# A change to a kernel

A Trainium2 kernel in raw Bass. Each change is traced through the code before it is run; then its result is given, and at the end why.

## The inputs

From the reference program:

~~~python
kernel_name = 'mk_xattn_seq_d2_seqx_r8_6285d1'
~~~

The reference program's inputs, by name, type and shape:

~~~text
x: float32 [4, 256, 512]
ctx_4096: float32 [4, 1601, 512]
fside_BxSxS_0: float32 [4, 256, 256]
~~~

## The kernel

This version passes the check below.

~~~python
import concourse.bass as bass
from concourse import mybir
from contextlib import ExitStack
def knn_blocks_kernel(nc: bass.Bass, x: bass.AP, ctx_4096: bass.AP, fside: bass.AP, out: bass.AP):
    fp32 = mybir.dt.float32
    fp32r = mybir.dt.float32r
    bf16 = mybir.dt.bfloat16
    ALU = mybir.AluOpType
    ACT = mybir.ActivationFunctionType
    P = 128
    B, C, N = x.shape
    POINT_DIM = ctx_4096.shape[1]
    BLOCKS = fside.shape[0]
    LAYERS = 2 * BLOCKS
    K = 8
    SLOPE = 0.01
    CH = C // P
    NB = N // P
    KT = POINT_DIM // P
    KREST = POINT_DIM - KT * P
    TAKEN = -3.4028234663852886e38
    CHUNKS = [range(0, 4), range(4, 8), range(8, KT + 1)]
    LOADS = [(0, 1, 0), (1, 1, 0), (2, 2, 0), (4, 4, 1), (8, 4, 2), (KT, 1, 2)]
    assert KT == 12 and NB == 4 and CH == 2 and K == 8
    es = ExitStack()
    with es:
        def sb(name, shape, dt):
            return es.enter_context(nc.sbuf_tensor(name, shape, dt))
        def sem(name):
            return es.enter_context(nc.semaphore(name))
        points = sb("points", [P, KT + 1, N], fp32)
        gram = sb("gram", [P, NB, N], fp32)
        dist = sb("dist", [P, NB, N], fp32)
        half_diag = sb("half_diag", [P, N], fp32)
        half_sq = sb("half_sq", [P, NB], fp32)
        top8 = sb("top8", [P, NB, K], fp32)
        marked = sb("marked", [P, NB, N], fp32)
        nbr = sb("nbr", [P, NB, N], bf16)
        adj = sb("adj", [P, B, NB, N], fp32r)
        ident = sb("ident", [P, P], fp32)
        ident_b = sb("ident_b", [P, P], bf16)
        ones = sb("ones", [P, P], fp32)
        eye_wide = sb("eye_wide", [P, 2 * N - P], fp32)
        w_raw = sb("w_raw", [P, BLOCKS, CH, C], fp32)
        w_t = sb("w_t", [P, BLOCKS, CH, C], fp32)
        state = sb("state", [P, B, CH, N], fp32)
        relu = sb("relu", [P, B, CH, N], fp32)
        y_hi = sb("y_hi", [P, 2, NB, C], fp32r)
        y_lo = sb("y_lo", [P, 2, NB, C], fp32r)
        bank = [es.enter_context(nc.psum_tensor(f"bank{i}", [P, N], fp32)) for i in range(8)]
        SQ_BANK, LOW_BANKS, TR_BANKS = 4, (5, 4), (4, 5)
        Y_BANKS = ((0, 1), (2, 3))
        OUT_BANKS = ((6, 7), (4, 5))
        FIRST_OUT_BANKS = ((6, 7), (6, 7))
        points_in = [sem(f"points_in_{n}") for n in range(len(LOADS))]
        w_in = sem("w_in")
        x_in = [sem(f"x_in_{b}") for b in range(B)]
        stored = sem("stored")
        eye_zeroed = sem("eye_zeroed")
        consts_ready = sem("consts_ready")
        w_turned = sem("w_turned")
        w_ready = sem("w_ready")
        chunk_used = sem("chunk_used")
        gram_done = sem("gram_done")
        gram_copied = sem("gram_copied")
        diag_ready = sem("diag_ready")
        sq_row_ready = sem("sq_row_ready")
        dist_ready = sem("dist_ready")
        low_turned = sem("low_turned")
        low_copied = sem("low_copied")
        marked_ready = sem("marked_ready")
        nbr_ready = sem("nbr_ready")
        nbr_turned = sem("nbr_turned")
        adj_ready = sem("adj_ready")
        relu_ready = sem("relu_ready")
        y_done = sem("y_done")
        y_hi_ready = sem("y_hi_ready")
        y_lo_ready = sem("y_lo_ready")
        out_done = sem("out_done")
        state_ready = sem("state_ready")
        block = es.enter_context(nc.Block())
        @block.sync
        def _(sp):
            def load_points(b, n):
                first, tiles, _ = LOADS[n]
                if first < KT:
                    src = ctx_4096[b, 0:KT * P, :].rearrange("(p t) c -> p t c", t=KT)[:, first:first + tiles, :]
                    dst = points[:, first:first + tiles, :]
                else:
                    src = ctx_4096[b, KT * P:POINT_DIM, :]
                    dst = points[0:KREST, KT, :]
                sp.dma_start(dst, src).then_inc(points_in[n], 16)
            for n in range(len(LOADS)):
                load_points(0, n)
            sp.dma_start(w_raw[:, :, :, :], fside.rearrange("l (h p) i -> p l h i", p=P)).then_inc(w_in, 16)
            for b in range(B):
                sp.dma_start(state[:, b, :, :], x[b, :, :].rearrange("(h p) n -> p h n", p=P)).then_inc(x_in[b], 16)
            with sp.Fori(1, B) as b:
                for n, (_, _, chunk) in enumerate(LOADS):
                    if chunk < 2:
                        sp.wait_ge(chunk_used, b * 2 - 1 + chunk)
                    else:
                        sp.wait_ge(gram_done, b * NB)
                    load_points(b, n)
            for b in range(B):
                for h in range(CH):
                    sp.wait_ge(state_ready, 2 * (B * (LAYERS - 1) + b) + h + 1)
                    sp.dma_start(out[b, h * P:(h + 1) * P, :], state[:, b, h, :]).then_inc(stored, 16)
            sp.wait_ge(stored, 16 * B * CH)
        @block.gpsimd
        def _(pool):
            pool.memset(ones[:, :], 1.0).then_inc(consts_ready, 1)
            pool.memset(ident[:, :], 0.0).then_inc(eye_zeroed, 1)
            pool.memset(ident_b[:, :], 0.0).then_inc(eye_zeroed, 1)
            pool.memset(eye_wide[:, :], 0.0).then_inc(eye_zeroed, 1)
            pool.wait_ge(eye_zeroed, 3)
            for tile in (ident[:, :], ident_b[:, :], eye_wide[:, N - P:N]):
                pool.affine_select(out=tile, in_=tile, compare_op=ALU.not_equal, fill=1.0, base=0,
                                   pattern=[[-1, P]], channel_multiplier=1).then_inc(consts_ready, 1)
        @block.tensor
        def _(pe):
            def gram_rows(b, chunk, i, first_batch=False):
                for t in CHUNKS[chunk]:
                    rows = P if t < KT else KREST
                    if i == 0:
                        for n, (first, _, _) in enumerate(LOADS):
                            if first == t:
                                pe.wait_ge(points_in[n], 16 * (b + 1))
                    if t == 0 and not first_batch:
                        pe.wait_ge(gram_copied, (b - 1) * NB + i + 1)
                    mm = nc.tensor.matmul(bank[i][:, 0:N - i * P], points[0:rows, t, i * P:(i + 1) * P],
                                          points[0:rows, t, i * P:N], start=(t == 0), stop=(t == KT))
                if chunk == 2:
                    mm.then_inc(gram_done, 1)
                elif i == NB - 1:
                    mm.then_inc(chunk_used, 1)
            def turn_weights(l):
                if l >= 2:
                    pe.wait_ge(w_ready, l - 1)
                for ih in range(CH):
                    for oh in range(CH):
                        mm = nc.tensor.transpose(bank[6 + l % 2][:, ih * C + oh * P:ih * C + (oh + 1) * P],
                                                 w_raw[:, l, oh, ih * P:(ih + 1) * P], ident[:, :])
                mm.then_inc(w_turned, 1)
            def square_row(b):
                pe.wait_ge(diag_ready, (b + 1) * NB)
                nc.tensor.matmul(bank[SQ_BANK][:, :], ones[:, :], half_diag[:, :],
                                 start=True, stop=True).then_inc(sq_row_ready, 1)
            def turn_distances(b):
                pe.wait_ge(dist_ready, (b + 1) * NB)
                for i, at in ((1, 0), (2, P)):
                    for j in range(i):
                        mm = nc.tensor.transpose(bank[LOW_BANKS[0]][:, at + j * P:at + (j + 1) * P],
                                                 dist[:, j, i * P:(i + 1) * P], ident[:, :])
                mm.then_inc(low_turned, 1)
                for j in range(NB - 1):
                    mm = nc.tensor.transpose(bank[LOW_BANKS[1]][:, j * P:(j + 1) * P],
                                             dist[:, j, (NB - 1) * P:N], ident[:, :])
                mm.then_inc(low_turned, 1)
            def turn_neighbours(b):
                pe.wait_ge(nbr_ready, (b + 1) * NB)
                for g in range(2):
                    pair = bank[TR_BANKS[g]][:, :].bitcast(bf16)
                    for jj in range(2):
                        for i in range(NB):
                            mm = nc.tensor.transpose(pair[:, jj * N + i * P:jj * N + (i + 1) * P],
                                                     nbr[:, i, (2 * g + jj) * P:(2 * g + jj + 1) * P], ident_b[:, :])
                    mm.then_inc(nbr_turned, 1)
            def y_step(s, w, b):
                pe.wait_ge(relu_ready, s + 1)
                for q in range(NB):
                    dst = bank[Y_BANKS[b % 2][q // 2]][:, (q % 2) * C:(q % 2 + 1) * C]
                    for h in range(CH):
                        mm = nc.tensor.matmul(dst, relu[:, b, h, q * P:(q + 1) * P], w_t[:, w, h, :],
                                              start=(h == 0), stop=(h == CH - 1))
                    if q % 2:
                        mm.then_inc(y_done, 1)
            def out_step(s, b, banks):
                for h in range(CH):
                    for q in range(NB):
                        if h == 0 and q % 2 == 0:
                            pe.wait_ge(y_lo_ready, 2 * s + q // 2 + 1)
                        for part in (y_hi, y_lo):
                            mm = nc.tensor.matmul(bank[banks[h]][:, :], part[:, b % 2, q, h * P:(h + 1) * P],
                                                  adj[:, b, q, :], start=(q == 0 and part is y_hi),
                                                  stop=(q == NB - 1 and part is y_lo))
                    mm.then_inc(out_done, 1)
            pe.wait_ge(consts_ready, 4)
            for i in range(NB):
                gram_rows(0, 0, i, first_batch=True)
            for i in range(NB):
                gram_rows(0, 1, i, first_batch=True)
            pe.wait_ge(w_in, 16)
            turn_weights(0)
            turn_weights(1)
            gram_rows(0, 2, 0, first_batch=True)
            turn_weights(2)
            turn_weights(3)
            for i in range(1, NB):
                gram_rows(0, 2, i, first_batch=True)
            with pe.Fori(1, B) as b:
                gram_rows(b, 0, 0)
                square_row(b - 1)
                for i in range(1, NB):
                    gram_rows(b, 0, i)
                turn_distances(b - 1)
                for i in range(NB):
                    gram_rows(b, 1, i)
                gram_rows(b, 2, 0)
                turn_neighbours(b - 1)
                for i in range(1, NB):
                    gram_rows(b, 2, i)
            pe.wait_ge(w_ready, BLOCKS)
            pe.wait_ge(gram_copied, (B - 1) * NB + 2)
            y_step(0, 0, 0)
            square_row(B - 1)
            pe.wait_ge(gram_copied, B * NB)
            y_step(1, 0, 1)
            turn_distances(B - 1)
            out_step(0, 0, FIRST_OUT_BANKS[0])
            y_step(2, 0, 2)
            pe.wait_ge(state_ready, 2)
            out_step(1, 1, FIRST_OUT_BANKS[1])
            y_step(3, 0, 3)
            pe.wait_ge(state_ready, 4)
            out_step(2, 2, FIRST_OUT_BANKS[0])
            turn_neighbours(B - 1)
            with pe.Fori(1, LAYERS) as l:
                for b in range(B):
                    y_step(l * B + b, l % BLOCKS, b)
                    if b == 0:
                        pe.wait_ge(adj_ready, 2 * B)
                    pe.wait_ge(state_ready, 2 * (l * B + b) - 2 * 2)
                    out_step(l * B + b - 1, (b - 1) % B, OUT_BANKS[(b - 1) % 2])
            pe.wait_ge(state_ready, 2 * (LAYERS * B - 2))
            out_step(LAYERS * B - 1, B - 1, OUT_BANKS[1])
        @block.scalar
        def _(act):
            def copy_gram(b, i):
                act.wait_ge(gram_done, b * NB + i + 1)
                nc.scalar.copy(gram[:, i, i * P:N], bank[i][:, 0:N - i * P]).then_inc(gram_copied, 1)
            def copy_low(b):
                act.wait_ge(low_turned, 2 * b + 1)
                nc.scalar.copy(dist[:, 1, 0:P], bank[LOW_BANKS[0]][:, 0:P]).then_inc(low_copied, 1)
                nc.scalar.copy(dist[:, 2, 0:2 * P], bank[LOW_BANKS[0]][:, P:3 * P]).then_inc(low_copied, 1)
                act.wait_ge(low_turned, 2 * b + 2)
                nc.scalar.copy(dist[:, 3, 0:3 * P], bank[LOW_BANKS[1]][:, 0:3 * P]).then_inc(low_copied, 1)
            def copy_adj(b):
                for g in range(2):
                    act.wait_ge(nbr_turned, 2 * b + g + 1)
                    nc.scalar.copy(adj[:, b, 2 * g:2 * g + 2, :],
                                   bank[TR_BANKS[g]][:, :].bitcast(bf16).rearrange("p (j n) -> p j n", j=2))\
                        .then_inc(adj_ready, 1)
            def y_high(s, b):
                for g in range(2):
                    act.wait_ge(y_done, 2 * s + g + 1)
                    nc.scalar.copy(y_hi[:, b % 2, 2 * g:2 * g + 2, :],
                                   bank[Y_BANKS[b % 2][g]][:, :].rearrange("p (q o) -> p q o", q=2))\
                        .then_inc(y_hi_ready, 1)
            for l in range(BLOCKS):
                act.wait_ge(w_turned, l + 1)
                nc.scalar.copy(w_t[:, l, :, :], bank[6 + l % 2][:, :].rearrange("p (h o) -> p h o", h=CH))\
                    .then_inc(w_ready, 1)
            with act.Fori(0, B - 1) as b:
                for i in range(NB):
                    copy_gram(b, i)
                copy_low(b)
                copy_adj(b)
            for i in range(NB):
                copy_gram(B - 1, i)
            y_high(0, 0)
            y_high(1, 1)
            copy_low(B - 1)
            y_high(2, 2)
            y_high(3, 3)
            copy_adj(B - 1)
            with act.Fori(1, LAYERS) as l:
                for b in range(B):
                    y_high(l * B + b, b)
        @block.vector
        def _(dve):
            def make_relu(b):
                nc.vector.scalar_tensor_tensor(relu[:, b, :, :], state[:, b, :, :], SLOPE, state[:, b, :, :],
                                               op0=ALU.mult, op1=ALU.max).then_inc(relu_ready, 1)
            def diagonals(b):
                for i in range(NB):
                    dve.wait_ge(gram_copied, b * NB + i + 1)
                    nc.vector.scalar_tensor_tensor(half_diag[:, i * P:(i + 1) * P], gram[:, i, i * P:(i + 1) * P], -0.5,
                                                   ident[:, :], op0=ALU.mult, op1=ALU.mult,
                                                   accum_out=half_sq[:, i:i + 1]).then_inc(diag_ready, 1)
            def distances(b):
                dve.wait_ge(diag_ready, (b + 1) * NB)
                dve.wait_ge(sq_row_ready, b + 1)
                for i in range(NB):
                    nc.vector.scalar_tensor_tensor(dist[:, i, i * P:N], bank[SQ_BANK][:, i * P:N], half_sq[:, i:i + 1],
                                                   gram[:, i, i * P:N], op0=ALU.add, op1=ALU.add)\
                        .then_inc(dist_ready, 1)
                dve.drain()
            def neighbours(b, i):
                nc.vector.max(top8[:, i, :], dist[:, i, :])
                dve.drain()
                nc.vector.match_replace(marked[:, i, :], top8[:, i, :], dist[:, i, :], TAKEN).then_inc(marked_ready, 1)
                if i < NB - 1:
                    dve.wait_ge(low_copied, b * (NB - 1) + i + 1)
                dve.wait_ge(marked_ready, b * NB + i + 1)
                nc.vector.scalar_tensor_tensor(nbr[:, i, :], marked[:, i, :], TAKEN,
                                               eye_wide[:, N - (i + 1) * P:2 * N - (i + 1) * P],
                                               op0=ALU.is_equal, op1=ALU.add).then_inc(nbr_ready, 1)
            def y_low(s, b):
                for g in range(2):
                    dve.wait_ge(y_hi_ready, 2 * s + g + 1)
                    nc.vector.tensor_tensor(y_lo[:, b % 2, 2 * g:2 * g + 2, :],
                                            bank[Y_BANKS[b % 2][g]][:, :].rearrange("p (q o) -> p q o", q=2),
                                            y_hi[:, b % 2, 2 * g:2 * g + 2, :].bitcast(fp32),
                                            ALU.subtract).then_inc(y_lo_ready, 1)
            def update(s, b, banks):
                for h in range(CH):
                    dve.wait_ge(out_done, 2 * s + h + 1)
                    nc.vector.scalar_tensor_tensor(state[:, b, h, :], bank[banks[h]][:, :], 1.0 / (K + 1),
                                                   state[:, b, h, :], op0=ALU.mult, op1=ALU.add)\
                        .then_inc(state_ready, 1)
            def update_and_relu(s, b, banks):
                update(s, b, banks)
                dve.wait_ge(state_ready, 2 * s + 2)
                make_relu(b)
            for b in range(B):
                dve.wait_ge(x_in[b], 16)
                make_relu(b)
            dve.wait_ge(consts_ready, 4)
            with dve.Fori(0, B - 1) as b:
                diagonals(b)
                distances(b)
                for i in range(NB):
                    neighbours(b, i)
            diagonals(B - 1)
            y_low(0, 0)
            distances(B - 1)
            y_low(1, 1)
            neighbours(B - 1, 0)
            neighbours(B - 1, 1)
            update_and_relu(0, 0, FIRST_OUT_BANKS[0])
            y_low(2, 2)
            neighbours(B - 1, 2)
            update_and_relu(1, 1, FIRST_OUT_BANKS[1])
            y_low(3, 3)
            neighbours(B - 1, 3)
            update_and_relu(2, 2, FIRST_OUT_BANKS[0])
            with dve.Fori(1, LAYERS) as l:
                for b in range(B):
                    y_low(l * B + b, b)
                    update_and_relu(l * B + b - 1, (b - 1) % B, OUT_BANKS[(b - 1) % 2])
            update(LAYERS * B - 1, B - 1, OUT_BANKS[1])
_INS = ['x', 'ctx_4096', 'fside_BxSxS_0']
_OUTS = [((4, 256, 512), 'float32')]
def kernel(**inputs):
    import numpy as _np
    import concourse.bacc as _bacc
    from concourse import mybir as _mybir
    from concourse.bass_utils import run_bass_kernel_spmd as _run
    nc = _bacc.Bacc("TRN2", target_bir_lowering=False, num_devices=1)
    arrays, args = {}, []
    for name in _INS:
        a = _np.ascontiguousarray(inputs[name])
        arrays[f"in_{name}_dram"] = a
        args.append(nc.dram_tensor(f"in_{name}_dram", a.shape, _mybir.dt.from_np(a.dtype), kind="ExternalInput").ap())
    for i, (shape, dtype) in enumerate(_OUTS):
        dt = _mybir.dt.from_np(_np.dtype(dtype))
        args.append(nc.dram_tensor(f"out_{i}_dram", shape, dt, kind="ExternalOutput").ap())
    knn_blocks_kernel(nc, *args)
    r = _run(nc, [arrays], core_ids=[0])
    return r.results[0]["out_0_dram"]
~~~

## The check

Each version is built for the chip and then run in the instruction-level simulator with its race detector on. The run must end, and the outputs must be finite and agree with the reference within bounds. A version can fail by a data race, a semaphore race, a deadlock, NaN or inf, wrong values, a read of memory that it has not written, or a refusal by the build. The simulator fills memory that was never written with NaN and refuses most reads of bytes that still belong to an earlier tile.

## Change 1, to the kernel above

~~~diff
--- before.py
+++ after.py
@@ -17,21 +17,30 @@
     CH = C // P
     NB = N // P
     KT = POINT_DIM // P
-    KREST = POINT_DIM - KT * P
+    HALF = P // 2
+    LAST = KT * P + HALF
+    WARM_UP = 7
     TAKEN = -3.4028234663852886e38
-    CHUNKS = [range(0, 4), range(4, 8), range(8, KT + 1)]
-    LOADS = [(0, 1, 0), (1, 1, 0), (2, 2, 0), (4, 4, 1), (8, 4, 2), (KT, 1, 2)]
-    assert KT == 12 and NB == 4 and CH == 2 and K == 8
+    CHUNKS = [range(0, 4), range(4, 8), range(8, KT)]
+    LOADS = [(0, 1, 0), (1, 1, 0), (2, 2, 0), (4, 4, 1), (8, 4, 2)]
+    assert KT == 12 and LAST == POINT_DIM - 1 and NB == 4 and CH == 2 and K == 8
     es = ExitStack()
     with es:
         def sb(name, shape, dt):
             return es.enter_context(nc.sbuf_tensor(name, shape, dt))
         def sem(name):
             return es.enter_context(nc.semaphore(name))
-        points = sb("points", [P, KT + 1, N], fp32)
+        points = sb("points", [P, KT, N], fp32)
+        rest = sb("rest", [P, N], fp32)
+        hi_lo = sb("hi_lo", [P, N], fp32r)
+        lo_hi = sb("lo_hi", [P, N], fp32r)
+        last_row = sb("last_row", [P, B, N], fp32)
+        last_col = sb("last_col", [P, B, NB], fp32)
         gram = sb("gram", [P, NB, N], fp32)
         dist = sb("dist", [P, NB, N], fp32)
         half_diag = sb("half_diag", [P, N], fp32)
+        diag_hi = sb("diag_hi", [P, N], fp32r)
+        diag_lo = sb("diag_lo", [P, N], fp32r)
         half_sq = sb("half_sq", [P, NB], fp32)
         top8 = sb("top8", [P, NB, K], fp32)
         marked = sb("marked", [P, NB, N], fp32)
@@ -39,7 +48,8 @@
         adj = sb("adj", [P, B, NB, N], fp32r)
         ident = sb("ident", [P, P], fp32)
         ident_b = sb("ident_b", [P, P], bf16)
-        ones = sb("ones", [P, P], fp32)
+        ones = sb("ones", [P, P], fp32r)
+        warm = sb("warm", [P, N], bf16)
         eye_wide = sb("eye_wide", [P, 2 * N - P], fp32)
         w_raw = sb("w_raw", [P, BLOCKS, CH, C], fp32)
         w_t = sb("w_t", [P, BLOCKS, CH, C], fp32)
@@ -53,17 +63,25 @@
         OUT_BANKS = ((6, 7), (4, 5))
         FIRST_OUT_BANKS = ((6, 7), (6, 7))
         points_in = [sem(f"points_in_{n}") for n in range(len(LOADS))]
+        rest_in = sem("rest_in")
+        last_in = sem("last_in")
         w_in = sem("w_in")
         x_in = [sem(f"x_in_{b}") for b in range(B)]
         stored = sem("stored")
         eye_zeroed = sem("eye_zeroed")
         consts_ready = sem("consts_ready")
+        warm_ready = sem("warm_ready")
+        last_col_ready = sem("last_col_ready")
+        rest_hi_ready = sem("rest_hi_ready")
+        rest_ready = sem("rest_ready")
         w_turned = sem("w_turned")
         w_ready = sem("w_ready")
         chunk_used = sem("chunk_used")
         gram_done = sem("gram_done")
-        gram_copied = sem("gram_copied")
+        gram_ready = sem("gram_ready")
         diag_ready = sem("diag_ready")
+        diag_hi_ready = sem("diag_hi_ready")
+        diag_split = sem("diag_split")
         sq_row_ready = sem("sq_row_ready")
         dist_ready = sem("dist_ready")
         low_turned = sem("low_turned")
@@ -83,16 +101,18 @@
         def _(sp):
             def load_points(b, n):
                 first, tiles, _ = LOADS[n]
-                if first < KT:
-                    src = ctx_4096[b, 0:KT * P, :].rearrange("(p t) c -> p t c", t=KT)[:, first:first + tiles, :]
-                    dst = points[:, first:first + tiles, :]
-                else:
-                    src = ctx_4096[b, KT * P:POINT_DIM, :]
-                    dst = points[0:KREST, KT, :]
-                sp.dma_start(dst, src).then_inc(points_in[n], 16)
+                src = ctx_4096[b, 0:KT * P, :].rearrange("(p t) c -> p t c", t=KT)
+                sp.dma_start(points[:, first:first + tiles, :], src[:, first:first + tiles, :])\
+                  .then_inc(points_in[n], 16)
+            def load_rest(b):
+                for half in range(2):
+                    sp.dma_start(rest[half * HALF:(half + 1) * HALF, :], ctx_4096[b, KT * P:LAST, :])\
+                      .then_inc(rest_in, 16)
             for n in range(len(LOADS)):
                 load_points(0, n)
+            load_rest(0)
             sp.dma_start(w_raw[:, :, :, :], fside.rearrange("l (h p) i -> p l h i", p=P)).then_inc(w_in, 16)
+            sp.dma_start(last_row[:, :, :], ctx_4096[:, LAST, :].partition_broadcast(P)).then_inc(last_in, 16)
             for b in range(B):
                 sp.dma_start(state[:, b, :, :], x[b, :, :].rearrange("(h p) n -> p h n", p=P)).then_inc(x_in[b], 16)
             with sp.Fori(1, B) as b:
@@ -102,6 +122,7 @@
                     else:
                         sp.wait_ge(gram_done, b * NB)
                     load_points(b, n)
+                load_rest(b)
             for b in range(B):
                 for h in range(CH):
                     sp.wait_ge(state_ready, 2 * (B * (LAYERS - 1) + b) + h + 1)
@@ -109,7 +130,7 @@
             sp.wait_ge(stored, 16 * B * CH)
         @block.gpsimd
         def _(pool):
-            pool.memset(ones[:, :], 1.0).then_inc(consts_ready, 1)
+            pool.memset(ones[:, :].bitcast(fp32), 1.0).then_inc(consts_ready, 1)
             pool.memset(ident[:, :], 0.0).then_inc(eye_zeroed, 1)
             pool.memset(ident_b[:, :], 0.0).then_inc(eye_zeroed, 1)
             pool.memset(eye_wide[:, :], 0.0).then_inc(eye_zeroed, 1)
@@ -121,16 +142,20 @@
         def _(pe):
             def gram_rows(b, chunk, i, first_batch=False):
                 for t in CHUNKS[chunk]:
-                    rows = P if t < KT else KREST
                     if i == 0:
                         for n, (first, _, _) in enumerate(LOADS):
                             if first == t:
                                 pe.wait_ge(points_in[n], 16 * (b + 1))
                     if t == 0 and not first_batch:
-                        pe.wait_ge(gram_copied, (b - 1) * NB + i + 1)
-                    mm = nc.tensor.matmul(bank[i][:, 0:N - i * P], points[0:rows, t, i * P:(i + 1) * P],
-                                          points[0:rows, t, i * P:N], start=(t == 0), stop=(t == KT))
+                        pe.wait_ge(gram_ready, b * NB - NB + i + 1)
+                    mm = nc.tensor.matmul(bank[i][:, 0:N - i * P], points[:, t, i * P:(i + 1) * P],
+                                          points[:, t, i * P:N], start=(t == 0), stop=False)
                 if chunk == 2:
+                    if i == 0:
+                        pe.wait_ge(rest_ready, 2 * (b + 1))
+                    for moving in (hi_lo, lo_hi):
+                        mm = nc.tensor.matmul(bank[i][:, 0:N - i * P], hi_lo[:, i * P:(i + 1) * P],
+                                              moving[:, i * P:N], start=False, stop=(moving is lo_hi))
                     mm.then_inc(gram_done, 1)
                 elif i == NB - 1:
                     mm.then_inc(chunk_used, 1)
@@ -143,9 +168,10 @@
                                                  w_raw[:, l, oh, ih * P:(ih + 1) * P], ident[:, :])
                 mm.then_inc(w_turned, 1)
             def square_row(b):
-                pe.wait_ge(diag_ready, (b + 1) * NB)
-                nc.tensor.matmul(bank[SQ_BANK][:, :], ones[:, :], half_diag[:, :],
-                                 start=True, stop=True).then_inc(sq_row_ready, 1)
+                pe.wait_ge(diag_split, b + 1)
+                nc.tensor.matmul(bank[SQ_BANK][:, :], ones[:, :], diag_hi[:, :], start=True, stop=False)
+                nc.tensor.matmul(bank[SQ_BANK][:, :], ones[:, :], diag_lo[:, :],
+                                 start=False, stop=True).then_inc(sq_row_ready, 1)
             def turn_distances(b):
                 pe.wait_ge(dist_ready, (b + 1) * NB)
                 for i, at in ((1, 0), (2, P)):
@@ -185,6 +211,9 @@
                                                   adj[:, b, q, :], start=(q == 0 and part is y_hi),
                                                   stop=(q == NB - 1 and part is y_lo))
                     mm.then_inc(out_done, 1)
+            pe.wait_ge(warm_ready, 1)
+            for _ in range(WARM_UP):
+                nc.tensor.matmul(bank[7][:, :], warm[:, 0:P], warm[:, :], start=True, stop=True)
             pe.wait_ge(consts_ready, 4)
             for i in range(NB):
                 gram_rows(0, 0, i, first_batch=True)
@@ -198,23 +227,24 @@
             turn_weights(3)
             for i in range(1, NB):
                 gram_rows(0, 2, i, first_batch=True)
-            with pe.Fori(1, B) as b:
-                gram_rows(b, 0, 0)
-                square_row(b - 1)
+            with pe.Fori(0, B - 1) as before:
+                gram_rows(before + 1, 0, 0)
+                square_row(before)
                 for i in range(1, NB):
-                    gram_rows(b, 0, i)
-                turn_distances(b - 1)
+                    gram_rows(before + 1, 0, i)
+                turn_distances(before)
                 for i in range(NB):
-                    gram_rows(b, 1, i)
-                gram_rows(b, 2, 0)
-                turn_neighbours(b - 1)
+                    gram_rows(before + 1, 1, i)
+                gram_rows(before + 1, 2, 0)
+                turn_neighbours(before)
                 for i in range(1, NB):
-                    gram_rows(b, 2, i)
+                    gram_rows(before + 1, 2, i)
+                pe.wait_ge(adj_ready, 2 * before + 2)
             pe.wait_ge(w_ready, BLOCKS)
-            pe.wait_ge(gram_copied, (B - 1) * NB + 2)
+            pe.wait_ge(gram_ready, (B - 1) * NB + 2)
             y_step(0, 0, 0)
             square_row(B - 1)
-            pe.wait_ge(gram_copied, B * NB)
+            pe.wait_ge(gram_ready, B * NB)
             y_step(1, 0, 1)
             turn_distances(B - 1)
             out_step(0, 0, FIRST_OUT_BANKS[0])
@@ -236,9 +266,13 @@
             out_step(LAYERS * B - 1, B - 1, OUT_BANKS[1])
         @block.scalar
         def _(act):
-            def copy_gram(b, i):
-                act.wait_ge(gram_done, b * NB + i + 1)
-                nc.scalar.copy(gram[:, i, i * P:N], bank[i][:, 0:N - i * P]).then_inc(gram_copied, 1)
+            def rest_high(b, first_batch=False):
+                act.wait_ge(rest_in, 32 * (b + 1))
+                if not first_batch:
+                    act.wait_ge(gram_done, b * NB)
+                for half, tile in enumerate((hi_lo, lo_hi)):
+                    at = slice(half * HALF, (half + 1) * HALF)
+                    nc.scalar.copy(tile[at, :], rest[at, :]).then_inc(rest_hi_ready, 1)
             def copy_low(b):
                 act.wait_ge(low_turned, 2 * b + 1)
                 nc.scalar.copy(dist[:, 1, 0:P], bank[LOW_BANKS[0]][:, 0:P]).then_inc(low_copied, 1)
@@ -257,17 +291,15 @@
                     nc.scalar.copy(y_hi[:, b % 2, 2 * g:2 * g + 2, :],
                                    bank[Y_BANKS[b % 2][g]][:, :].rearrange("p (q o) -> p q o", q=2))\
                         .then_inc(y_hi_ready, 1)
+            rest_high(0, first_batch=True)
             for l in range(BLOCKS):
                 act.wait_ge(w_turned, l + 1)
                 nc.scalar.copy(w_t[:, l, :, :], bank[6 + l % 2][:, :].rearrange("p (h o) -> p h o", h=CH))\
                     .then_inc(w_ready, 1)
             with act.Fori(0, B - 1) as b:
-                for i in range(NB):
-                    copy_gram(b, i)
+                rest_high(b + 1)
                 copy_low(b)
                 copy_adj(b)
-            for i in range(NB):
-                copy_gram(B - 1, i)
             y_high(0, 0)
             y_high(1, 1)
             copy_low(B - 1)
@@ -282,14 +314,34 @@
             def make_relu(b):
                 nc.vector.scalar_tensor_tensor(relu[:, b, :, :], state[:, b, :, :], SLOPE, state[:, b, :, :],
                                                op0=ALU.mult, op1=ALU.max).then_inc(relu_ready, 1)
-            def diagonals(b):
+            def last_columns():
+                for b in range(B):
+                    for i in range(NB):
+                        nc.vector.scalar_tensor_tensor(marked[:, b, i * P:(i + 1) * P], last_row[:, b, i * P:(i + 1) * P], 1.0, ident[:, :],
+                                                       op0=ALU.mult, op1=ALU.mult,
+                                                       accum_out=last_col[:, b, i:i + 1]).then_inc(last_col_ready, 1)
+            def rest_low(b):
+                for half, (high, low) in enumerate(((hi_lo, lo_hi), (lo_hi, hi_lo))):
+                    at = slice(half * HALF, (half + 1) * HALF)
+                    dve.wait_ge(rest_hi_ready, 2 * b + half + 1)
+                    nc.vector.tensor_tensor(low[at, :], rest[at, :], high[at, :].bitcast(fp32), ALU.subtract)\
+                        .then_inc(rest_ready, 1)
+            def gram_and_diagonals(b):
                 for i in range(NB):
-                    dve.wait_ge(gram_copied, b * NB + i + 1)
+                    dve.wait_ge(gram_done, b * NB + i + 1)
+                    nc.vector.scalar_tensor_tensor(gram[:, i, i * P:N], last_row[:, b, i * P:N], last_col[:, b, i:i + 1],
+                                                   bank[i][:, 0:N - i * P], op0=ALU.mult, op1=ALU.add)\
+                        .then_inc(gram_ready, 1)
+                    dve.wait_ge(gram_ready, b * NB + i + 1)
                     nc.vector.scalar_tensor_tensor(half_diag[:, i * P:(i + 1) * P], gram[:, i, i * P:(i + 1) * P], -0.5,
                                                    ident[:, :], op0=ALU.mult, op1=ALU.mult,
                                                    accum_out=half_sq[:, i:i + 1]).then_inc(diag_ready, 1)
+                dve.wait_ge(diag_ready, b * NB + NB)
+                nc.vector.tensor_copy(diag_hi[:, :], half_diag[:, :]).then_inc(diag_hi_ready, 1)
+                dve.wait_ge(diag_hi_ready, b + 1)
+                nc.vector.tensor_tensor(diag_lo[:, :], half_diag[:, :], diag_hi[:, :].bitcast(fp32), ALU.subtract)\
+                    .then_inc(diag_split, 1)
             def distances(b):
-                dve.wait_ge(diag_ready, (b + 1) * NB)
                 dve.wait_ge(sq_row_ready, b + 1)
                 for i in range(NB):
                     nc.vector.scalar_tensor_tensor(dist[:, i, i * P:N], bank[SQ_BANK][:, i * P:N], half_sq[:, i:i + 1],
@@ -323,16 +375,22 @@
                 update(s, b, banks)
                 dve.wait_ge(state_ready, 2 * s + 2)
                 make_relu(b)
+            nc.vector.memset(warm[:, :], 1.0).then_inc(warm_ready, 1)
+            rest_low(0)
+            dve.wait_ge(consts_ready, 4)
+            dve.wait_ge(last_in, 16)
+            last_columns()
             for b in range(B):
                 dve.wait_ge(x_in[b], 16)
                 make_relu(b)
-            dve.wait_ge(consts_ready, 4)
+            dve.wait_ge(last_col_ready, B * NB)
             with dve.Fori(0, B - 1) as b:
-                diagonals(b)
+                gram_and_diagonals(b)
+                rest_low(b + 1)
                 distances(b)
                 for i in range(NB):
                     neighbours(b, i)
-            diagonals(B - 1)
+            gram_and_diagonals(B - 1)
             y_low(0, 0)
             distances(B - 1)
             y_low(1, 1)
~~~

### Trace

1. Hunks in order.
- Constants: `KREST` goes, `HALF`=64, `LAST`=1600, `WARM_UP`=7. `CHUNKS[2]` is 8..11 and `LOADS` has five entries.
- SBUF: `points` loses a tile. `rest`, `hi_lo`, `lo_hi`, `last_row`, `last_col`, `diag_hi`, `diag_lo`, `warm` are new. `ones` becomes fp32r.
- Semaphores: `rest_in`, `last_in`, `warm_ready`, `last_col_ready`, `rest_hi_ready`, `rest_ready`, `diag_hi_ready`, `diag_split` are new. `gram_copied` becomes `gram_ready`.
- sync: `load_rest` twice per batch, and a broadcast load of `last_row`.
- gpsimd: `ones` is set through a bitcast.
- tensor: two fp32r matmuls end each gram group, the square row is split, bank 7 is warmed, the loop counts `before`, and it ends with an `adj_ready` wait.
- scalar: gram copies go, `rest_high` arrives.
- vector: `last_columns`, `rest_low`, `gram_and_diagonals`.

2. Shapes. The assert gives POINT_DIM = 1601. Rows 0..1535 lie in `points`, rows 1536..1599 (64) go to both halves of `rest`, and row 1600 goes to `last_row`. All rows are covered once. `ctx_4096[:, LAST, :]` is [4, 512], so the broadcast is [128, 4, 512], as `last_row` is.

3. Does the split give the right product? `rest_high` writes hi into `hi_lo[0:64]` and `lo_hi[64:128]`. `rest_low` writes `rest - hi` into `lo_hi[0:64]` and `hi_lo[64:128]`. `hi_lo.T @ hi_lo` is hi·hi + lo·lo, and `hi_lo.T @ lo_hi` is hi·lo + lo·hi. The sum is the full product. All 128 partitions of both tiles are written before PE passes `rest_ready >= 2*(b+1)`.

4. Row 1600. `last_columns` multiplies a 128-column piece by `ident` and accumulates it, so `last_col[p,b,i]` is the value at column i*128+p. The gram instruction then forms row*col + bank, the missing outer product. It has one PSUM tensor input (`bank[i]`); the Trainium skill (PSUM) limits VectorE to one. Its widths are 512, 384, 256, 128 on all tensor operands. `last_in` and `consts_ready` are waited first, and `last_col_ready >= 16` precedes the loop. That wait also finishes the scratch writes to `marked`, whose middle dim NB=4 holds b=0..3.

5. `rest` reuse. For b=1, the last load waits `gram_done >= 4`, then `load_rest(1)` runs. `gram_done` 1 already needed `rest_ready` 2, hence both subtractions and both ACT copies of batch 0. `rest_in` targets are 32, 64, 96, 128. A batch's two DMAs start only after the previous total was consumed, and the wait needs both complete, so no partial mix can satisfy it.

6. `hi_lo`/`lo_hi` reuse. `rest_high(b+1)` waits `gram_done >= (b+1)*4`, so the PE reads of batch b are finished. DVE has passed the same count inside `gram_and_diagonals(b)`. DVE's earlier reads of hi lie behind `rest_ready`, which precedes those matmuls. Closed for b=0, 1 and 2.

7. Can the loop stall? Trip 0: PE gives `gram_done` 4. DVE makes `gram_ready` 1..4 and `diag_split` 1 without PE's next batch. SP needs `chunk_used` 1, 2 and `gram_done` 4, all from the prologue, so `rest_in` reaches 64. ACT gives `rest_hi_ready` 3, 4; DVE gives `rest_ready` 4 and enters `distances(0)`. PE passes `gram_ready` 1, issues the square row, takes `dist_ready` 4, and turns distances. ACT copies them, DVE makes `nbr_ready` 4, PE turns, and ACT makes `adj_ready` 2, the value of the end wait. PE's `gram_rows(1,2,0)` needs `rest_ready` 4, already issued before `distances(0)`. Trip 2 has the same shape: `adj_ready` 6 and `rest_ready` 8.

8. Prologue. ACT does `rest_high(0)` before weight copies. It depends on DMA only. DVE does `warm` and `rest_low(0)` before the constants. PE waits `warm_ready`, then the points. No edge returns from these to PE, so PE reaches `gram_rows(0,2,0)`.

9. What did the removed ACT copies order? ACT formerly ran `copy_adj(b)` before the next gram copies, protecting banks 4 and 5 from the next `square_row` and `turn_distances`. The new line `pe.wait_ge(adj_ready, 2 * before + 2)` does this directly, on the last trip too (6), ahead of `square_row(B - 1)` and `out_step(0, 0, ...)`. Copies out of banks 4 and 5 by `copy_low` precede `turn_neighbours` through `low_copied` and `nbr_ready`.

10. Gram banks. PE rewrites bank i at t=0 after `gram_ready >= b*4-4+i+1`: for b=1, 1..4; for b=3, 9..12. `gram_ready` comes from the DVE reader itself. The tail waits 14 before Y banks 0, 1 and 16 before banks 2, 3. Accumulation starts with `start=(t == 0)` and each bank holds one group, so interleaving across banks clears no bits of another.

11. Same-engine reads on DVE. The gram write is followed by `gram_ready >= b*NB+i+1`; the diagonal by `diag_ready`; `diag_hi` by `diag_hi_ready`. Dropping `diag_ready` from `distances` is covered by the wait in `gram_and_diagonals`, so `half_sq` is finished. Rewriting `gram` in the next batch follows the `drain()` in `distances`. `half_diag` is rewritten after `sq_row_ready`, which follows `diag_split`.

12. `diag_hi`/`diag_lo` reuse: PE reads them in `square_row(b)`; DVE waited `sq_row_ready >= b+1` before continuing. Each column of `half_diag` has one nonzero, and hi plus lo restores close to fp32 precision. `dist` ranking should keep its quality.

13. Tail. PE: `y_step(0)`, `square_row(3)` on `diag_split` 4, `gram_ready` 16, `y_step(1)`, then `dist_ready` 16. DVE: grams, `y_low(0,0)` on `y_hi_ready`, `distances(3)` on `sq_row_ready` 4. ACT leaves its loop into `y_high(0,0)`. No cycle.

14. Warm-up. `warm` is fully written, bank 7 is only written, and `turn_weights(1)` overwrites it later on PE. The Trainium skill (TensorE) says matmuls complete in program order.

15. Operands. `rest_low` half 1 starts all operands at partition 64, so both SBUF inputs share a quadrant. Two doubts remain: `ones` is filled as fp32 and read as fp32r, where 1.0 is exact, and `last_col[:, b, i:i+1]` is a pointer scalar at a loop-register offset. The Trainium skill does not say that either is refused; these stay open risks.

16. Space in bytes: points 24576, rest and splits 6144, last 8256, gram/dist/marked 24576, diagonals 6144, small 144, nbr 4096, adj 32768, constants 5888, weights 16384, state/relu 32768, y 16384. The sum is 178128, about 174 KiB against 208 KiB.

17. Weighing: no race, stall or value fault was found. The riskiest access is PE's reuse of banks 4 and 5 after ACT lost its gram copies, closed by `pe.wait_ge(adj_ready, 2 * before + 2)`. What remains is a build refusal over the fp32r `ones` or the dynamic scalar. The forecast is a pass.

Verdict before the run: it passes the check (chance of passing: 80 in 100).

### Result

The version passed the check.

## Why change 1 passed

A near version failed with a data race:

~~~text
RaceCondition: Single-core race (core 0)
WRITE(scratch) without proper synchronization with prior op WRITE(scratch) which is DVE instruction #4, but this WRITE is only synchronized with DVE instructions through #0.
[cut]
~~~

From that version to this one:

~~~diff
--- before.py
+++ after.py
@@ -37,5 +37,4 @@
         last_row = sb("last_row", [P, B, N], fp32)
         last_col = sb("last_col", [P, B, NB], fp32)
-        scratch = sb("scratch", [P, P], fp32)
         gram = sb("gram", [P, NB, N], fp32)
         dist = sb("dist", [P, NB, N], fp32)
@@ -118,6 +117,4 @@
                 sp.dma_start(state[:, b, :, :], x[b, :, :].rearrange("(h p) n -> p h n", p=P)).then_inc(x_in[b], 16)
             with sp.Fori(1, B) as b:
-                sp.wait_ge(rest_ready, b * 2)
-                load_rest(b)
                 for n, (_, _, chunk) in enumerate(LOADS):
                     if chunk < 2:
@@ -126,4 +123,5 @@
                         sp.wait_ge(gram_done, b * NB)
                     load_points(b, n)
+                load_rest(b)
             for b in range(B):
                 for h in range(CH):
@@ -242,4 +240,5 @@
                 for i in range(1, NB):
                     gram_rows(before + 1, 2, i)
+                pe.wait_ge(adj_ready, 2 * before + 2)
             pe.wait_ge(w_ready, BLOCKS)
             pe.wait_ge(gram_ready, (B - 1) * NB + 2)
@@ -319,5 +318,5 @@
                 for b in range(B):
                     for i in range(NB):
-                        nc.vector.scalar_tensor_tensor(scratch[:, :], last_row[:, b, i * P:(i + 1) * P], 1.0, ident[:, :],
+                        nc.vector.scalar_tensor_tensor(marked[:, b, i * P:(i + 1) * P], last_row[:, b, i * P:(i + 1) * P], 1.0, ident[:, :],
                                                        op0=ALU.mult, op1=ALU.mult,
                                                        accum_out=last_col[:, b, i:i + 1]).then_inc(last_col_ready, 1)
~~~

The easiest place to break is `last_columns()`. It issues B * NB = 16 instructions on the vector engine with no wait between them, and each has a full-size output nobody needs, besides its `accum_out`. Here that output is `marked[:, b, i * P:(i + 1) * P]`. Four values of `b` and four 128-column pieces give 16 disjoint regions, so no two writes meet. `last_col[:, b, i:i + 1]` is likewise a separate element each time. `dve.wait_ge(last_col_ready, B * NB)` then waits for 16 before the loop, so `match_replace` rewrites `marked` only after all of them.

The near version sent all 16 outputs to one `scratch[:, :]`. Its message names a `WRITE(scratch)` against a prior `WRITE(scratch)`, DVE instruction #4, with synchronization only through #0. Both are writes of that loop; likely #4 is its first and the other its second, since the message does not name the second. The increment of `last_col_ready` existed, but nothing waited on it between two trips.

The deciding rule comes from the message: queue order on the vector engine does not order two writes of the same bytes. The Trainium skill's vector page gives a measured case only for read after write. `scratch` is never read; a chip run of either version is not run.

The trace in hindsight. The forecast was right. Step 4 decided it only in part: it noticed that the products go to `marked`, that its middle dimension holds b=0..3, and that `last_col_ready >= 16` finishes them. It never asked whether the 16 unwaited writes overlap each other, and step 11, on same-engine order, left them out. Step 17 named banks 4 and 5 as the riskiest access, whose closing line holds. No step bearing on the verdict is false; only step 1 miscounts, since `load_rest` is called once per batch and issues two DMAs. The recount gives 178128 bytes, `rest_in` targets 32 to 128 and `adj_ready` 2, 4, 6. The pass settles step 15's doubts for the build and simulator: the bitcast fill of `ones` and the scalar `last_col[:, b, i:i+1]` at a loop offset are accepted.

To carry over. When added instructions on one engine run back to back for their `accum_out`, check that their throwaway main outputs are disjoint or separated by waits, and that a wait covers them all before that buffer's next use.
